# A change to a kernel

A Trainium2 kernel in raw Bass. Each change is traced through the code before it is run; then its result is given, and at the end why.

## The inputs

From the reference program:

~~~python
kernel_name = 'mk_flamingo_gated_d1_seqx_r2_ab2b24'
~~~

The reference program's inputs, by name, type and shape:

~~~text
x: float32 [4, 1024, 512]
ctx_1024: float32 [4, 1024, 512]
mask_BxS2_ik0: int32 [4, 1024]
g_xattn: float32 [1]
g_ffn: float32 [1]
L0_xattn_Wq: float32 [512, 512]
L0_xattn_bq: float32 [512]
L0_xattn_Wk: float32 [512, 512]
L0_xattn_bk: float32 [512]
L0_xattn_Wv: float32 [512, 512]
L0_xattn_bv: float32 [512]
L0_xattn_Wo: float32 [512, 512]
L0_xattn_bo: float32 [512]
L0_ffn_W1: float32 [2048, 512]
L0_ffn_b1: float32 [2048]
L0_ffn_W2: float32 [512, 2048]
L0_ffn_b2: float32 [512]
~~~

## The kernel

This version passes the check below. Parts that the changes do not touch are left out, as marked.

~~~python
from contextlib import ExitStack
import concourse.bass as bass
from concourse import mybir
F32 = mybir.dt.float32
F16 = mybir.dt.float16
BF16 = mybir.dt.bfloat16
I32 = mybir.dt.int32
ALU = mybir.AluOpType
ACT = mybir.ActivationFunctionType
AX = mybir.AxisListType
RMAX = bass.bass_isa.ReduceOp.max
P = 128
B, S, D, H, DK, F = 4, 1024, 512, 16, 32, 2048
TOK = B * S
DC = D // P
FC = F // P
HALF = 512
GH = P // DK
# ... lines 19 to 25 stand in the diff
SM_SCALE = float(DK) ** -0.5
MAX_ROW = 64.0
BIAS_ROWS = 6
BIAS_Q, BIAS_K = 32768.0, 28768.0
MAGIC = 12582912.0
def hold(eng, semaphore, value, passed):
    eng.wait_ge(semaphore, value)
    eng.sem_inc(passed, 1)
def ffn_piece(d, b, s):
    return d["W2T"].rearrange("(q c p) e -> q p c e", c=DC, p=P)[b] if s else d["W1T"].rearrange("(q p) f -> q p f", p=P)[b]
def stage_project(nc, d, k):
    with ExitStack() as ctx:
        sb = lambda n, s, t: ctx.enter_context(nc.sbuf_tensor(n, s, t))
        sem = lambda n: ctx.enter_context(nc.semaphore(n))
# ... lines 40 to 45 stand in the diff
        m_in = sb("mask_in", [P, 2, HALF], I32)
        keep = sb("keep", [P, HALF], F32)
        stats = sb("ln_stats", [P, 4, 6], F32)
        mv = sb("ln_mean_var", [P, 4, 2], F32)
        std = sb("ln_std", [P, 4], F32)
        rstd = sb("ln_rstd", [P, 4], F32)
        xn = sb("xn", [P, 4, D], F32)
        xh = sb("xnT_hi", [P, DC, HALF], F16)
        xl = sb("xnT_lo", [P, DC, HALF], F16)
        kf = sb("k_f32", [P, 4, HALF], F32)
        km = sb("k_kept", [P, 4, HALF], F32)
        qf = sb("q_f32", [P, 4, HALF], F32)
        row_keep = vf[0:B, 1, 2:4].rearrange("p t e -> p (t e)")
        row_mask = row_keep.bitcast(I32)
        key_rows = vf[0:B, 1, 0:2].rearrange("p t e -> p (t e)").bitcast(F16).rearrange("p (i s) -> p i s", i=2)
        parts = k.w_int[:].rearrange("p i n -> p (i n)").bitcast(F16).rearrange("p (i s e t) -> p i s e t", i=4, s=2, e=4)
        kh, kl, qh, ql = (parts[:, i] for i in range(4))
        tp = [ctx.enter_context(nc.psum_tensor(f"xn_turned{i}", [P, HALF], F32)) for i in range(2)]
        RING = 6
        pj = [ctx.enter_context(nc.psum_tensor(f"proj{i}", [P, HALF], F32)) for i in range(RING)]
        x_loaded, c_loaded, m_loaded, w_loaded = ([sem(f"{n}_loaded{i}") for i in range(2)] for n in ("x", "ctx", "mask", "ffn_w"))
        w_topped = sem("ffn_w_topped")
        stats_done, aggr_done, std_ready, rstd_ready = sem("stats_done"), sem("aggr_done"), sem("std_ready"), sem("rstd_ready")
        xn_ready, keep_ready = sem("xn_ready"), sem("keep_ready")
        turned, xh_ready, xl_ready = sem("xn_turned"), sem("xnT_hi_ready"), sem("xnT_lo_ready")
        ch_ready, cl_ready = sem("ctxT_hi_ready"), sem("ctxT_lo_ready")
# ... lines 72 to 79 stand in the diff
        consts_done, fill_done, gate_ready = sem("constants_done"), sem("row_constants_done"), sem("gate_ready")
        row_step, rows_out = sem("key_row_step"), sem("key_rows_stored")
        block = ctx.enter_context(nc.Block())
        def chunks(eng, chunk):
            chunk(0, 1, False)
            with eng.Fori(1, B - 1) as b:
                for s in range(2):
                    chunk(b, s, False)
            chunk(B - 1, 0, False)
            chunk(B - 1, 1, True)
        OUT = 12
        STORES = 8
        @block.sync
        def _(sp):
            def load(b, s, first=False):
                n = 2 * b + s
                if not first:
                    hold(sp, cl_ready, n + 1, sp_passed)
                    sp.dma_start(c_in[:, s], d["ctxT"][b].rearrange("(c p) t -> p c t", p=P)[:, :, s * HALF:(s + 1) * HALF]).then_inc(c_loaded[s], 16)
                    hold(sp, xn_ready, 4 * (n + 1), sp_passed)
                    sp.dma_start(x_in[:, s], d["x"][b].rearrange("(h t p) e -> h p t e", h=2, p=P)[s]).then_inc(x_loaded[s], 16)
                hold(sp, keep_ready, n + 1, sp_passed)
# ... lines 102 to 118 stand in the diff
            weight = lambda i, name: sp.dma_start(raw[:, i], d[name].rearrange("(c p) e -> p c e", p=P)).then_inc(w_in[i], 16)
            weight(0, "WkT")
            sp.dma_start(c_in[:, 0], d["ctxT"][0].rearrange("(c p) t -> p c t", p=P)[:, :, 0:HALF]).then_inc(c_loaded[0], 16)
            weight(1, "WvT")
            sp.dma_start(x_in[:, 0], d["x"][0].rearrange("(h t p) e -> h p t e", h=2, p=P)[0]).then_inc(x_loaded[0], 16)
            weight(2, "WqT")
            weight(3, "WoT")
            load(0, 0, first=True)
            with sp.Fori(0, B - 1) as b:
                load(b, 1)
                store(b, 0)
                load(b + 1, 0)
                store(b, 1)
            load(B - 1, 1)
            store(B - 1, 0)
            for s in range(2):
                sp.wait_ge(stored[s], 16 * STORES * 2)
            sp.wait_ge(w_topped, 2 + 2 * B)
# ... lines 137 to 146 stand in the diff
            pool.sem_inc(ch_ready, 1)
            step = sem("pool_step")
            n_step = 0
            def chain(ins):
                nonlocal n_step
                ins.then_inc(step, 1)
                n_step += 1
                pool.wait_ge(step, n_step)
            for i, g in enumerate((d["g_xattn"], d["g_ffn"])):
                pool.dma_start(gate[:, i:i + 1], g.rearrange("(o e) -> o e", o=1).to_broadcast([P, 1])).then_inc(gate_in, 16)
            pool.dma_start(row_mask, d["mask"]).then_inc(mask_in, 16)
            nc.gpsimd.memset(k.ones[:], 1.0)
            nc.gpsimd.memset(k.ones_rows[:], 1.0)
            nc.gpsimd.memset(k.eps[:], EPS)
# ... lines 161 to 166 left out
            pool.sem_inc(consts_done, 1)
# ... lines 168 to 182 left out
            def parts(b, s):
                n = 2 * b + s
                pool.wait_ge(c_loaded[s], 16 * (b + 1))
                hold(pool, projected, OUT * n + 8, pool_passed)
                nc.gpsimd.tensor_copy(ch[:, s], c_in[:, s]).then_inc(ch_ready, 1)
                pool.wait_ge(ch_ready, n + 1)
                for c in range(DC):
                    last = nc.gpsimd.tensor_tensor(cl[:, s, c], c_in[:, s, c], ch[:, s, c], ALU.subtract)
                last.then_inc(cl_ready, 1)
# ... lines 192 to 204 left out
        def _(pe):
            pe.sem_inc(projected, 2 * OUT)
            pe.sem_inc(turned, 2 * DC)
            def product(n, j, lh, ll, rh, rl):
                pe.wait_ge(evacuated, OUT * n + j + 1 + OUT - RING)
                for c in range(DC):
                    for part, (a, w) in enumerate(((lh, rh), (lh, rl), (ll, rh))):
                        last = nc.tensor.matmul(pj[j % RING][:], a(c), w(c), start=(c == 0 and part == 0),
                                                stop=(c == DC - 1 and part == 2))
                last.then_inc(projected, 1)
            def turn(n, c):
                pe.wait_ge(xl_ready, DC * n + c + 1 + 2)
                for i in range(4):
                    last = nc.tensor.transpose(tp[c % 2][:, i * P:(i + 1) * P], xn[:, i, c * P:(c + 1) * P], k.id32[:])
                last.then_inc(turned, 1)
            pe.wait_ge(consts_done, 1)
# ... lines 221 to 237 left out
                        if t < 3:
                            turn(n, t + 1)
                    pe.wait_ge(lo_done, 3)
                    pe.wait_ge(xl_ready, DC * (n + 2))
                    for e in range(4):
                        sl = slice(e * P, e * P + P)
                        product(n, 8 + e, lambda c: k.wh[:, 2, c, sl], lambda c: k.wl[:, 2, c, sl],
                                lambda c: xh[:, c], lambda c: xl[:, c])
        @block.scalar
        def _(act):
            act.sem_inc(evacuated, OUT)
            for s in range(2):
                act.sem_inc(stored[s], 16 * STORES)
            def deviation(n):
# ... lines 252 to 262 stand in the diff
                    nc.scalar.activation(kf[:, e], pj[e % RING][:], ACT.Identity, scale=1 / W_UP,
                                         bias=k.bk[:, e:e + 1]).then_inc(evacuated, 1)
                def high(c):
                    act.wait_ge(turned, DC * (n + 2) + c + 1)
                    if c == 0:
                        act.wait_ge(projected, OUT * (n + 1) + OUT)
                    nc.scalar.copy(xh[:, c], tp[c % 2][:]).then_inc(xh_ready, 1)
                for t in range(4):
                    act.wait_ge(projected, OUT * (n + 2) + 5 + t)
                    if t == 0:
                        act.wait_ge(stored[s], 16 * STORES * (b + 1))
# ... lines 274 to 279 stand in the diff
                        high(t + 1)
                    if head and t == 0:
                        high_weight(2)
                    if head and t == 3:
                        high_weight(3)
# ... lines 285 to 290 stand in the diff
                    act.wait_ge(projected, OUT * (n + 2) + 9 + e)
                    act.wait_ge(q_lo, 4 * n + e + 1)
                    nc.scalar.activation(qf[:, e], pj[(8 + e) % RING][:], ACT.Identity, scale=1 / W_UP,
                                         bias=k.bq[:, e:e + 1]).then_inc(evacuated, 1)
            for dst, src in ((k.bk, d["bk"]), (k.bq, d["bq"])):
                act.dma_start(dst[:], src.rearrange("(c p) -> p c", p=P), allow_slow_non_contiguous=True).then_inc(cols_in, 16)
            def high_weight(i):
                act.wait_ge(w_in[i], 16)
                nc.scalar.activation(k.wh[:, i], raw[:, i], ACT.Copy, scale=W_UP).then_inc(hi_done, 1)
# ... lines 300 to 305 stand in the diff
            chunks(act, chunk)
        @block.vector
        def _(dve):
            dve.sem_inc(xn_ready, 8)
            dve.sem_inc(w_topped, 2)
            dve.sem_inc(keep_ready, 2)
            dve.sem_inc(xl_ready, DC)
            dve.sem_inc(km_ready, 4)
# ... lines 314 to 320 stand in the diff
                    nc.vector.bn_stats(stats[:, t], x_in[:, s, t]).then_inc(stats_done, 1)
# ... lines 322 to 327 stand in the diff
                dve.wait_ge(std_ready, n + 1)
                nc.vector.reciprocal(rstd[:], std[:]).then_inc(rstd_ready, 1)
                dve.wait_ge(rstd_ready, n + 2)
                dve.wait_ge(turned, DC * (n + 2))
                for t in range(4):
                    nc.vector.tensor_scalar(xn[:, t], x_in[:, s, t], mv[:, t, 0:1], rstd[:, t:t + 1],
                                            ALU.subtract, ALU.mult).then_inc(xn_ready, 1)
            def chunk(b, s, last, head=False):
                n = 2 * b + s
                dve.wait_ge(keep_ready, n + 3)
                dve.wait_ge(stored[s], 16 * STORES * (b + 1))
                def keys(e):
                    dve.wait_ge(evacuated, OUT * (n + 1) + e + 1)
                    dve.wait_ge(k_lo, 4 * n + e + 1)
# ... lines 342 to 348 left out
                    nc.vector.tensor_tensor(xl[:, c], tp[c % 2][:], xh[:, c], ALU.subtract).then_inc(xl_ready, 1)
                if head:
                    low(0)
                    low(1)
                    keys(0)
                    low_weight(2)
                    low(2)
                    low(3)
                    for e in range(1, 4):
                        keys(e)
                    low_weight(3)
                else:
                    for e in range(4):
                        keys(e)
# ... lines 363 to 369 stand in the diff
                    dve.wait_ge(evacuated, OUT * (n + 1) + 9 + e)
                    nc.vector.tensor_copy(qh[:, s, e], qf[:, e]).then_inc(q_hi, 1)
                    dve.wait_ge(q_hi, 4 * n + e + 1)
                    nc.vector.tensor_tensor(ql[:, s, e], qf[:, e], qh[:, s, e], ALU.subtract).then_inc(q_lo, 1)
            def low_weight(i):
                dve.wait_ge(hi_done, i + 1)
                nc.vector.scalar_tensor_tensor(out=k.wl[:, i], in0=raw[:, i], scalar=W_UP, in1=k.wh[:, i],
                                               op0=ALU.mult, op1=ALU.subtract).then_inc(lo_done, 1)
            low_weight(0)
            dve.wait_ge(mask_in, 16)
            nc.vector.tensor_scalar(row_keep, row_mask, 0, None, ALU.not_equal).then_inc(row_step, 1)
            dve.wait_ge(first_ch_ready, 1)
            nc.vector.tensor_tensor(cl[:, 0], c_in[:, 0], ch[:, 0], ALU.subtract).then_inc(cl_ready, 1)
# ... lines 383 to 394 stand in the diff
            nc.vector.tensor_scalar(k.bo[:], k.bo[:], k.gate[:, 0:1], None, ALU.mult)
            nc.vector.tensor_scalar(k.b2[:], k.b2[:], k.gate[:, 1:2], None, ALU.mult)
            nc.vector.tensor_scalar(k.gate_up[:], k.gate[:, 0:1], 1 / W_UP, None, ALU.mult)
            chunks(dve, chunk)
STACK_LOADS = 7 + GH
def load_stacks(sp, d, k, q, ks, t, loaded):
    part = lambda name: d[name].rearrange("t (h p) s -> t p h s", p=DK)[t]
    for i, name in enumerate(("QH", "QH", "QL")):
        sp.dma_start(q[i * DK:(i + 1) * DK], part(name)).then_inc(loaded, 16)
    for i, name in enumerate(("KH", "KL", "KH")):
        sp.dma_start(ks[i * DK:(i + 1) * DK], part(name)).then_inc(loaded, 16)
    sp.dma_start(q[3 * DK:P], k.q_rows[:]).then_inc(loaded, 16)
    for h in range(GH):
        sp.dma_start(ks[3 * DK:P, h], d["key_rows"][t]).then_inc(loaded, 16)
def stage_attend(nc, d, k):
    with ExitStack() as ctx:
        out = OutputBuffers(nc, ctx, k)
        sb = lambda n, s, t: ctx.enter_context(nc.sbuf_tensor(n, s, t))
        sem = lambda n: ctx.enter_context(nc.semaphore(n))
        KP = KT // 2
        STEPS = 2 * KP
        SU = STEPS * GH
        MU = GH * S // P
        RING = 3
        NB = 3
        BLOCKS = HALF // DK
        stacks = k.w_int[:].rearrange("p i n -> p (i n)").bitcast(F16).rearrange("p (i h s) -> p i h s", i=4, h=GH)
        qs = [k.qs0, stacks[:, 0], stacks[:, 1]]
        ks = [k.ks0, stacks[:, 2], stacks[:, 3]]
        v = [sb(f"v{i}", [P, KT, P], F32) for i in range(NB)]
        prob = k.x2[:, 0:16].rearrange("p (s h j) e -> p s h j e", s=2, h=GH)
# ... lines 426 to 432 left out
        on = sb("o_norm", [P, HALF], F32)
        oh = sb("o_hi", [P, 2, HALF], F16)
        ol = sb("o_lo", [P, 2, HALF], F16)
        ring = [ctx.enter_context(nc.psum_tensor(f"ring{i}", [P, 2, HALF], F32)) for i in range(RING)]
        oacc = ctx.enter_context(nc.psum_tensor("o_acc", [P, HALF], F32))
        dacc = ctx.enter_context(nc.psum_tensor("sum_acc", [P, HALF], F32))
        banks = [r[:, j] for r in ring for j in range(2)] + [oacc[:], dacc[:]]
        loaded = [sem(f"group_loaded{i}") for i in range(NB)]
# ... lines 441 to 449 left out
        block = ctx.enter_context(nc.Block())
        LOADS = STACK_LOADS + 1
# ... lines 452 to 455 left out
        def units(step):
            count, out = {"S": 0, "M": 0, "V": 0}, []
            for kind in STEP:
                i = count[kind]
                count[kind] += 1
                if kind == "S":
                    out.append(("S", GH * step + i))
                elif kind == "M":
                    m = GH * step + i
# ... lines 465 to 469 left out
                else:
                    out.append(("V", (step - 1, i)))
            return out
        FULL = [u for s in range(STEPS) for u in units(s)]
        RINGED = [u for u in FULL if u[0] != "V"]
        PREPARE = [("M", i) for i in range(MU // 2)] + [("X", 0)] + [("M", i) for i in range(MU // 2, AHEAD)]
        FROM = -len(PREPARE) % RING
        assert len(RINGED) % RING == 0 and OWN <= GH * TURN_OWN and OWN + MU // 2 <= GH * TURN_NEXT
        def head_and_tile(i):
            half, i = divmod(i, MU // 2)
            h, q = divmod(i, KT // 2)
            return h, half * KT // 2 + q
# ... lines 482 to 485 left out
        def _(sp):
            def load(t, buf):
                if t >= 2:
                    sp.wait_ge(scores_done, SU * t)
                if t == 0:
                    sp.sem_inc(loaded[0], 16 * STACK_LOADS)
                else:
                    load_stacks(sp, d, k, qs[buf], ks[buf], t, loaded[buf])
                if t >= 2:
                    sp.wait_ge(pv_done, STEPS * (t - 1) + 2)
                sp.dma_start(v[buf][:], d["V"][t]).then_inc(loaded[buf], 16)
            def max_rows(t, buf, x):
                sp.wait_ge(xt_copied, 2 * t + x + 1)
                cols = slice(x * HALF, (x + 1) * HALF)
                for h in range(GH):
                    sp.dma_start(qs[buf][3 * DK:P, h, cols], xt[h * XR:(h + 1) * XR, cols]).then_inc(rows_landed[x], 16)
            def body(t, u, buf, first, prepare):
                if t + 2 < GROUPS:
                    load(t + 2, (buf + 2) % NB)
                max_rows(t, buf, 1)
                if not first:
                    store(t - 1, 1)
                if prepare:
                    max_rows(t + 1, (buf + 1) % NB, 0)
                else:
                    for s in range(2):
                        sp.wait_ge(o_stored[s], 32 * (GROUPS // B + 1))
                        out.load_o(sp, d, 0, s)
                store(t, 0)
            def store(t, hf):
                sp.wait_ge(ol_ready, 2 * t + hf + 1)
                cols = slice(hf * HALF, (hf + 1) * HALF)
# ... lines 518 to 523 stand in the diff
            max_rows(0, 0, 0)
            steps(sp, body)
            store(GROUPS - 1, 1)
            out.sync(nc, sp, d, k, o_stored)
        @block.tensor
        def _(pe):
            def after(kind, i, t):
                if kind == "S":
                    pe.wait_ge(exp_done, SU * (t + 1) + i + 1)
                elif kind == "M":
                    pe.wait_ge(max_done, MU * (t + 1) + i + 1)
                elif kind == "N":
                    pe.wait_ge(max_done, MU * t + i + 1)
                elif kind == "X":
# ... lines 538 to 540 left out
            def maximum(slot, i, buf):
                h, q = head_and_tile(i)
                for j in range(2):
                    for c in range(0, P, DK):
                        last = nc.tensor.matmul(ring[slot][c:c + DK, j], qs[buf][:, h, q * P + c:q * P + c + DK],
                                                ks[buf][:, h, j * HALF:(j + 1) * HALF], tile_position=(0, c), start=True, stop=True)
                last.then_inc(max_scored, 1)
            def turn(slot, x, t):
                pe.wait_ge(e_ready, 2 * t + x + 1)
                for j in range(4):
                    for c in range(0, P, DK):
                        last = nc.tensor.matmul(ring[slot][c:c + DK, 0, j * P:(j + 1) * P], k.extra[:, 4 * x + j, c:c + DK], k.id16[:],
                                                tile_position=(0, c), start=True, stop=True)
                last.then_inc(x_turned, 1)
            def product(s, part, t, buf):
                hf, kp = divmod(s, KP)
                if part < 2:
                    kt = 2 * kp + part
                    if part == 0:
                        pe.wait_ge(exp_done, SU * (t + 1) + GH * (s + 1))
                        if kp == 0:
                            pe.wait_ge(o_taken, 2 * t + hf)
                    for h in range(GH):
                        last = nc.tensor.matmul(oacc[h * DK:(h + 1) * DK], v[buf][:, kt, h * DK:(h + 1) * DK], prob[:, s % 2, h, part],
                                                tile_position=(0, h * DK), start=(kt == 0), stop=(kt == KT - 1))
                    if kt == KT - 1:
                        last.then_inc(o_summed, 1)
                else:
                    pe.wait_ge(pair_done, SU * t + GH * (s + 1))
                    if kp == 0:
                        pe.wait_ge(sums_taken, 2 * t + hf)
                    for h in range(GH):
                        last = nc.tensor.matmul(dacc[h * DK:(h + 1) * DK], k.ones[:], pair[:, s % 2, h],
                                                tile_position=(0, h * DK), start=(kp == 0), stop=(kp == KP - 1))
                    last.then_inc(pv_done, 1)
            def body(t, u, buf, first, prepare):
                at = 0
                seen = [(kind, i, t - 1) for kind, i in (PREPARE if first else RINGED)[-RING:]]
                for kind, i in FULL:
                    if kind == "V":
# ... lines 581 to 583 left out
                        elif not first:
# ... lines 585 to 592 left out
                    if kind == "S":
                        s, h = divmod(i, GH)
                        hf, kp = divmod(s, KP)
                        if kp == 0 and h == 0:
                            pe.wait_ge(rows_landed[hf], 16 * GH * (t + 2))
                        for j in range(2):
                            kt = 2 * kp + j
                            for c in range(0, P, DK):
                                last = nc.tensor.matmul(ring[slot][c:c + DK, j], ks[buf][:, h, kt * P + c:kt * P + c + DK],
                                                        qs[buf][:, h, hf * HALF:(hf + 1) * HALF], tile_position=(0, c), start=True, stop=True)
                        last.then_inc(scores_done, 1)
                    elif kind == "M":
                        if i == 0:
                            pe.wait_ge(loaded[(buf + 1) % NB], 16 * LOADS * (u + 1 + (buf + 1) // NB))
                        maximum(slot, i, (buf + 1) % NB)
                    elif kind == "N":
                        maximum(slot, i, buf)
                    else:
# ... lines 611 to 617 stand in the diff
                    pe.wait_ge(max_done if before == "M" else xt_copied, j + 1)
                if kind == "M":
# ... lines 620 to 625 stand in the diff
            pe.wait_ge(exp_done, SU * (GROUPS + 1))
            out.tensor(nc, pe, k, banks, {6: (o_taken, 2 * GROUPS), 7: (sums_taken, 2 * GROUPS)})
        @block.gpsimd
        def _(pool):
            def body(t, u, buf, first, prepare):
                for i in range(SU):
                    s, h = divmod(i, GH)
                    pool.wait_ge(exp_done, SU * (t + 1) + i + 1)
                    nc.gpsimd.tensor_tensor(pair[:, s % 2, h], prob[:, s % 2, h, 0], prob[:, s % 2, h, 1], ALU.add).then_inc(pair_done, 1)
            out.weight_maximum(nc, pool)
            for i in range(2):
                pool.wait_ge(x_loaded[i], 16)
                add_output_bias(nc, k, i)
            steps(pool, body)
            out.gpsimd(nc, pool, k)
        @block.scalar
        def _(act):
            def copy_rows(slot, x, t):
                act.wait_ge(rows_landed[x], 16 * GH * (t + 1))
                act.wait_ge(x_turned, 2 * (t + 1) + x + 1)
                nc.scalar.copy(xt[:, x * HALF:(x + 1) * HALF], ring[slot][:, 0]).then_inc(xt_copied, 1)
            def minus_max(half, t):
                act.wait_ge(max_done, MU * t + (half + 1) * MU // 2)
                act.wait_ge(x_turned, 2 * t + half + 1)
                tiles = slice(half * KT // 2, (half + 1) * KT // 2)
                ex = k.extra[:].rearrange("p q (h r) -> p h r q", r=XR)
                nc.scalar.activation(ex[:, :, 0, tiles], mraw[:, half * MU // 2:(half + 1) * MU // 2].rearrange("p (h q) -> p h q", h=GH),
# ... lines 653 to 664 left out
            def body(t, u, buf, first, prepare):
                at = 0
                for kind, i in FULL:
                    if kind == "V" or (kind in "MX" and not prepare):
# ... lines 669 to 671 left out
                    if kind == "S":
                        s, h = divmod(i, GH)
# ... lines 674 to 685 left out
                        if (s, h) == (0, 3) and not first:
# ... lines 687 to 689 left out
                        if (s, h) == (3, 0) and not first:
# ... lines 691 to 694 left out
            for x in range(2):
                act.sem_inc(rows_landed[x], 16 * GH)
            for n, (kind, i) in enumerate(PREPARE):
# ... lines 698 to 705 left out
        def _(dve):
            def maximum(slot, i, t):
                half, at = divmod(i, MU // 2)
                dve.wait_ge(max_scored, MU * t + i + 1)
                if at == 0 and t > 0:
                    dve.wait_ge(e_ready, 2 * t + half - 1)
# ... lines 712 to 723 left out
            def normalize(hf, t):
                n = 2 * t + hf
                dve.wait_ge(rec_ready, n + 1)
                dve.wait_ge(o_taken, n + 1)
                dve.wait_ge(oh_ready, n)
                nc.vector.tensor_tensor(on[:], osum[:], rec[:], ALU.mult).then_inc(on_ready, 1)
# ... lines 730 to 735 left out
            AFTER = {(1, 0): sums_out, (2, 0): invert, (2, 2): normalize, (3, 2): low}
            def body(t, u, buf, first, prepare):
# ... lines 738 to 740 left out
                for s in range(STEPS):
                    m = 0
                    for kind, i in units(s):
                        if kind == "V":
# ... lines 745 to 755 left out
                        if kind in "MN" and (s % KP, m - 1) in AFTER:
# ... lines 757 to 759 left out
                            elif not first:
# ... lines 761 to 767 left out
            for n, (kind, i) in enumerate(PREPARE):
# ... lines 769 to 771 left out
            for piece in (sums_out, invert, normalize, low):
                piece(1, GROUPS - 1)
            out.vector(nc, dve, k, banks)
def load_x(eng, d, k, b, s, loaded):
    eng.dma_start(k.xb[s], d["x"][b].rearrange("(h t p) e -> h p t e", h=2, p=P)[s]).then_inc(loaded, 16)
def add_output_bias(nc, k, s):
    return nc.gpsimd.tensor_tensor(k.xb[s], k.xb[s], k.bo[:].rearrange("p (o e) -> p o e", o=1).to_broadcast([P, 4, D]), ALU.add)
class OutputBuffers:
    def __init__(self, nc, ctx, k):
        sb = lambda n, s, t: ctx.enter_context(nc.sbuf_tensor(n, s, t))
        sem = lambda n: ctx.enter_context(nc.semaphore(n))
        TILES = TOK // P
        self.oh, self.ol = k.wh[:, 0:GH // 2], k.wl[:, 0:GH // 2]
# ... lines 785 to 790 left out
        self.spare = sb("table_spare", [P, 1], F32)
# ... lines 792 to 798 left out
        self.through = ctx.enter_context(nc.sbuf_tensor("ln2_passed_through", [P, 2, D], BF16))
        self.summed, self.mean_ready, self.squared = sem("ln2_summed"), sem("ln2_mean_ready"), sem("ln2_squared")
    def load_o(self, sp, d, b, s):
        cols = slice(s * HALF, (s + 1) * HALF)
        groups = lambda name: d[name].rearrange("(b g) p t -> b p g t", g=GH)[b]
# ... lines 804 to 832 left out
    def tensor(self, nc, pe, k, banks, free):
        pe.sem_inc(self.projected, 8)
        for b in range(B):
            for s in range(2):
                n = 2 * b + s
                pe.wait_ge(self.o_in[s], 32 * (b + 1))
                for t in range(4):
# ... lines 840 to 842 left out
                    for g in range(GH):
                        a, al = self.oh[:, s, g, t * P:(t + 1) * P], self.ol[:, s, g, t * P:(t + 1) * P]
                        for part, (l, r) in enumerate(((a, k.wh), (a, k.wl), (al, k.wh))):
                            last = nc.tensor.matmul(banks[4 * s + t], l, r[:, 3, g], start=(g == 0 and part == 0),
                                                    stop=(g == GH - 1 and part == 2))
                    last.then_inc(self.projected, 1)
    def scalar(self, nc, act, d, k):
        out = k.w_int[:].rearrange("p i (b n) -> p i b n", b=B)
        nc.scalar.activation(self.spare[:], k.eps[:], ACT.Sqrt)
# ... lines 852 to 867 left out
        nc.scalar.activation(std(0), var(0), ACT.Sqrt, scale=1.0 / D, bias=k.eps[:, 0:1]).then_inc(self.std_ready, 1)
        act.wait_ge(self.aggr_done, TOK // P // 2)
        nc.scalar.activation(std(2), var(2), ACT.Sqrt, bias=k.eps[:, 0:1]).then_inc(self.std_ready, 1)
        nc.scalar.activation(self.spare[:], k.eps[:], ACT.Gelu)
# ... lines 872 to 888 left out
    def vector(self, nc, dve, k, banks):
        stats, mv, ext, std = self.stats, self.mv, self.ext, self.std
        for n in range(2 * B):
# ... lines 892 to 897 left out
            def statistics(t):
                dve.wait_ge(self.x2_ready, 4 * (n + 2) + t + 1)
                if t == 2 and n > 0:
                    dve.wait_ge(self.aggr_done, 2 * n)
                nc.vector.bn_stats(stats[:, t], k.x2[:, 4 * n + t]).then_inc(self.stats_done, 1)
            def extrema(t, many):
                dve.wait_ge(self.x2_ready, 4 * (n + 2) + t + many)
                for m, op in enumerate((ALU.max, ALU.min)):
# ... lines 906 to 911 left out
            if n < 2 * B - 1:
                for t in range(4):
                    residual(t)
                for t in range(2, 4):
                    statistics(t)
                extrema(0, 4)
                aggregate()
            else:
                for t in range(4):
                    residual(t)
                    if t >= 2:
                        statistics(t)
# ... lines 924 to 934 left out
        for m, op in enumerate((ALU.add, ALU.subtract)):
            nc.vector.tensor_tensor(k.top2[:, :, m], ext[:, m], k.shift2[:], op)
def stage_up(nc, d, k):
    with ExitStack() as ctx:
        sb = lambda n, s, t: ctx.enter_context(nc.sbuf_tensor(n, s, t))
        sem = lambda n: ctx.enter_context(nc.semaphore(n))
        TILES, TC = TOK // P, TOK // S
        PER = TILES // TC
        UNITS = TC * FC
        NG, NX, NQ = 8, 8, 2
# ... lines 945 to 950 left out
        RING = 4
        ring = [ctx.enter_context(nc.psum_tensor(f"hid{i}", [P, 2, HALF], F32)) for i in range(RING)]
        odd_scaled = sem("first_odd_tiles_scaled")
        first_scaled, first_rounded, first_quantized = sem("first_tiles_scaled"), sem("first_tiles_rounded"), sem("first_tiles_quantized")
        coef_ready, scaled, clipped = sem("scale_shift_ready"), sem("x_scaled"), sem("x_clipped")
        rounded, quantized = sem("x_rounded"), sem("x_quantized")
        xq_turned, copied = sem("xq_turned"), sem("xq_copied")
        multiplied, gelu_done, top_step = sem("hidden_multiplied"), sem("gelu_done"), sem("extrema_done")
        stored = [sem(f"gelu_stored{i}") for i in range(NG)]
        block = ctx.enter_context(nc.Block())
        SPLIT = 4
        FLOW = [("T", i) for i in range(PER // 2)]
        for u in range(SPLIT):
            FLOW += [("A", u), ("T", PER // 2 + u)]
        for u in range(UNITS):
            FLOW.append(("B" if u < SPLIT else "H", u))
            if u % 2 and PER + u // 2 < TILES:
                FLOW.append(("T", PER + u // 2))
# ... lines 969 to 978 stand in the diff
            for u in range(STORED):
                sp.wait_ge(gelu_done, done("H", u))
                sp.dma_start(d["G"][u // FC][u % FC], gelu(u)).then_inc(stored[u % NG], 16)
            for i in range(NG):
                sp.wait_ge(stored[i], 16 * STORED // NG)
        @block.gpsimd
        def _(pool):
            def bias(c):
                x2 = k.x2[:, 4 * c:4 * (c + 1)]
                nc.gpsimd.tensor_tensor(x2, x2, k.b2[:].rearrange("p (o e) -> p o e", o=1).to_broadcast([P, 4, D]), ALU.add)
            def scale(i):
                if i - NX < PER:
                    pool.wait_ge(first_quantized, i - NX + 1)
                else:
# ... lines 993 to 1015 left out
        def _(dve):
# ... lines 1017 to 1027 left out
            for r, (half, first, n) in enumerate(HALVES):
                dve.wait_ge(gelu_done, done(half, first + n - 1))
                run = g[:, first:first + n, 0:HALF] if half == "A" else g[:, first:first + n, HALF:S]
                nc.vector.tensor_reduce(k.toph[:, r, 0:1], run, AX.XY, ALU.max)
                nc.vector.tensor_reduce(k.toph[:, r, 1:2], run, AX.XY, ALU.min, negate=True).then_inc(top_step, 1)
            for r, (first, n) in enumerate(RUNS, len(HALVES)):
                dve.wait_ge(gelu_done, done("H", first + n - 1))
                run = g[:, first % NG:first % NG + n] if first < STORED else k.kept[:, first - STORED:first - STORED + n]
# ... lines 1036 to 1039 left out
        def _(pe):
            par.across(nc, pe, k, turned, spread)
            for n, (kind, i) in enumerate(FLOW):
# ... lines 1043 to 1049 left out
                if kind == "T":
# ... lines 1051 to 1054 left out
                    for c in range(DC):
                        last = nc.tensor.transpose(out[:, 0].bitcast(BF16)[:, c * P:(c + 1) * P], xq[:, i % NQ, c * P:(c + 1) * P], k.idb[:])
                    last.then_inc(xq_turned, 1)
                    continue
                tc, m = divmod(i, FC)
                if m == 0:
                    pe.wait_ge(copied, PER // 2 if kind == "A" else PER * (tc + 1))
                for j in {"A": (0,), "B": (1,), "H": (0, 1)}[kind]:
                    for c in range(DC):
                        last = nc.tensor.matmul(out[:, j], k.w_int[:, 0, c * F + m * P:c * F + (m + 1) * P],
                                                xqT[:, tc % 2, c, j * HALF:(j + 1) * HALF],
                                                start=(c == 0), stop=(c == DC - 1))
                last.then_inc(multiplied, 1)
        @block.scalar
        def _(act):
# ... lines 1070 to 1081 left out
            for n, (kind, i) in enumerate(FLOW):
# ... lines 1083 to 1093 left out
                if i % 2 == 0 and kind != "A":
                    take_off(PER + i // 2)
                act.wait_ge(multiplied, done(kind, i))
                if NG <= i < STORED:
                    act.wait_ge(top_step, run_of(i - NG) + 1)
                    act.wait_ge(stored[i % NG], 16 * (i // NG))
                cols = {"A": slice(0, HALF), "B": slice(HALF, S), "H": slice(0, S)}[kind]
                nc.scalar.activation(gelu(i)[:, cols], src[:].rearrange("p j t -> p (j t)")[:, cols], ACT.Gelu,
                                     bias=k.b1[:, i % FC:i % FC + 1], scale=par.both).then_inc(gelu_done, 1)
class Params:
    def __init__(self, nc, ctx, name):
        sb = lambda n, s: ctx.enter_context(nc.sbuf_tensor(f"{name}_{n}", s, F32))
        self.top, self.all, self.par = sb("top", [P, 2]), sb("top_all", [P, 2]), sb("par", [P, 8])
        self.diag = ctx.enter_context(nc.sbuf_tensor(f"{name}_top_diagonal", [2, 2], F32))
        self.column = ctx.enter_context(nc.sbuf_tensor(f"{name}_top_column", [2, 1], F32))
        self.top_ready = ctx.enter_context(nc.semaphore(f"{name}_top_ready"))
        self.top_turned = ctx.enter_context(nc.semaphore(f"{name}_top_turned"))
        self.diag_ready = ctx.enter_context(nc.semaphore(f"{name}_top_diagonal_ready"))
        self.all_ready = ctx.enter_context(nc.semaphore(f"{name}_top_all_ready"))
        self.step = ctx.enter_context(nc.semaphore(f"{name}_params_step"))
# ... lines 1114 to 1144 left out
def stage_down(nc, d, k):
    with ExitStack() as ctx:
        sb = lambda n, s, t: ctx.enter_context(nc.sbuf_tensor(n, s, t))
        sem = lambda n: ctx.enter_context(nc.semaphore(n))
        CH = 2 * B
        Q = 4
        NQ = FC // Q
        PIECES = CH * NQ
        NG = 4
# ... lines 1154 to 1157 left out
        banks = [ctx.enter_context(nc.psum_tensor(f"down{i}", [P, D], F32)) for i in range(8)]
# ... lines 1159 to 1173 left out
        block = ctx.enter_context(nc.Block())
        @block.sync
        def _(sp):
            for at, (n, q) in enumerate(LOADED):
# ... lines 1178 to 1186 left out
        def _(pool):
            for c, n in enumerate(CHUNKS[:-1]):
# ... lines 1189 to 1235 left out
        def _(pe):
            par.across(nc, pe, k, turned, spread)
            for c in range(CH):
                for i in range(FC):
# ... lines 1240 to 1244 left out
                    for t in range(4):
                        last = nc.tensor.matmul(banks[4 * (c % 2) + t][:], hq[:, c % 2, m, t * P:(t + 1) * P],
                                                k.w_int[:, 1, m * D:(m + 1) * D], start=(i == 0), stop=(i == FC - 1))
                last.then_inc(multiplied, 1)
def build(nc, d):
# ... lines 1250 to 1252 left out
    with ExitStack() as ctx:
        sb = lambda n, s, t: ctx.enter_context(nc.sbuf_tensor(n, s, t))
# ... lines 1255 to 1259 left out
        k.eps = sb("eps", [P, 1], F32)
# ... lines 1261 to 1265 left out
        k.x2 = sb("x2", [P, TOK // P, D], F32)
        k.w_int = sb("ffn_w_int", [P, 2, DC * F], BF16)
        with ExitStack() as attention:
            sa = lambda n, s, t: attention.enter_context(nc.sbuf_tensor(n, s, t))
            k.wh, k.wl = sa("w_hi", [P, 4, DC, D], F16), sa("w_lo", [P, 4, DC, D], F16)
            k.ch, k.cl = sa("ctxT_hi", [P, 2, DC, HALF], F16), sa("ctxT_lo", [P, 2, DC, HALF], F16)
            k.xb = [t[:].rearrange("p s c t -> p (s c t)").bitcast(F32).rearrange("p (t e) -> p t e", e=D) for t in (k.ch, k.cl)]
            with ExitStack() as inner:
                si = lambda n, s, t: inner.enter_context(nc.sbuf_tensor(n, s, t))
                k.bq, k.bk, k.bv = si("bq_cols", [P, DC], F32), si("bk_cols", [P, DC], F32), si("bv_cols", [P, GROUPS], F32)
                k.id16 = si("identity_f16", [P, P], F16)
                k.ones = si("ones", [P, DK], F32)
                k.x_in, k.c_in = (k.x2[:, 8 * i:8 * (i + 1)].rearrange("p (s t) e -> p s t e", s=2) for i in range(2))
                k.qs0, k.ks0 = (k.x2[:, 24 + 4 * i:28 + 4 * i].rearrange("p t e -> p (t e)").bitcast(F16).rearrange("p (h s) -> p h s", h=GH)
# ... lines 1280 to 1285 stand in the diff
        k.toph = sb("gelu_extrema", [P, TOPS, 2], F32)
        stage_up(nc, d, k)
        stage_down(nc, d, k)
_SCRATCH = {"QH": ((GROUPS, P, S), F16), "QL": ((GROUPS, P, S), F16), "KH": ((GROUPS, P, S), F16), "KL": ((GROUPS, P, S), F16),
            "V": ((GROUPS, P, KT, P), F32), "key_rows": ((GROUPS, XR, S), F16), "OH": ((GROUPS, P, S), F16),
            "OL": ((GROUPS, P, S), F16), "G": ((TOK // S, FC, P, S), F32)}
def kernel(**inputs):
    import numpy as np
    import concourse.bacc as bacc
    from concourse.bass_utils import run_bass_kernel_spmd
    a = {n: np.asarray(v) for n, v in inputs.items()}
    layout = {
        "x": a["x"], "ctxT": a["ctx_1024"].transpose(0, 2, 1), "mask": a["mask_BxS2_ik0"],
        "g_xattn": a["g_xattn"], "g_ffn": a["g_ffn"],
# ... lines 1300 to 1314 left out
~~~

## The check

Each version is built for the chip and then run in the instruction-level simulator with its race detector on. The run must end, and the outputs must be finite and agree with the reference within bounds. A version can fail by a data race, a semaphore race, a deadlock, NaN or inf, wrong values, a read of memory that it has not written, or a refusal by the build. The simulator fills memory that was never written with NaN and refuses most reads of bytes that still belong to an earlier tile.

## Change 1, to the kernel above

~~~diff
--- before.py
+++ after.py
@@ -19,7 +19,7 @@
 GROUPS = B * H // GH
 KT = S // P
 KEPT = 8
-TOPS = 21
+TOPS = 24
 XR = P - 3 * DK
 W_UP = 64.0
 EPS = 1e-5
@@ -40,6 +40,7 @@
         x_in, c_in, ch, cl = k.x_in, k.c_in, k.ch, k.cl
         raw = k.w_int[:].rearrange("p i n -> p (i n)").bitcast(F32).rearrange("p (i c e) -> p i c e", i=4, c=DC)
         any_kept = sb("any_kept", [B, 1], F32)
+        spare = sb("root_table_spare", [P, 1], F32)
         gate = sb("gate_raw", [P, 2], F32)
         vf = k.x2[:, 16:24].rearrange("p (s t) e -> p s t e", s=2)
         w_raw = k.x2[:, 24:32].rearrange("p (s n) e -> p s (n e)", s=2)
@@ -72,8 +73,7 @@
         projected, evacuated = sem("projected"), sem("evacuated")
         sp_passed, dve_passed, pool_passed = sem("sp_passed"), sem("dve_passed"), sem("pool_passed")
         km_ready, k_hi, k_lo, q_hi, q_lo = sem("k_kept_ready"), sem("k_hi_ready"), sem("k_lo_ready"), sem("q_hi_ready"), sem("q_lo_ready")
-        stored = [sem(f"parts_stored{i}") for i in range(2)]
-        group_loaded = sem("group0_loaded")
+        stored, group_loaded = k.parts_stored, k.group0_loaded
         w_in = [sem(f"weight_loaded{i}") for i in range(4)]
         hi_done, lo_done, first_ch_ready = sem("weight_hi_done"), sem("weight_lo_done"), sem("first_ctx_hi_ready")
         cols_in, gate_in, rows_in, mask_in = sem("bias_cols_loaded"), sem("gate_loaded"), sem("bias_rows_loaded"), sem("row_mask_loaded")
@@ -102,17 +102,18 @@
                 sp.dma_start(m_in[:, s], d["mask"].rearrange("(b o) t -> b o t", o=1)[b][:, s * HALF:(s + 1) * HALF].to_broadcast([P, HALF])).then_inc(m_loaded[s], 16)
                 hold(sp, w_topped, n + 1, sp_passed)
                 sp.dma_start(w_raw[:, s] if s == 0 else w_raw[:, s].rearrange("p (c e) -> p c e", e=D), ffn_piece(d, b, s)).then_inc(w_loaded[s], 16)
-            def store(b, s):
+            def store(b, s, last=False):
                 n = 2 * b + s
                 cols = slice(s * HALF, (s + 1) * HALF)
                 groups = lambda name: d[name].rearrange("(b g) p t -> b p g t", g=GH)[b]
                 hold(sp, k_lo, 4 * (n + 2), sp_passed)
                 sp.dma_start(groups("KH")[:, :, cols], kh[:, s]).then_inc(stored[s], 16)
                 sp.dma_start(groups("KL")[:, :, cols], kl[:, s]).then_inc(stored[s], 16)
-                hold(sp, evacuated, OUT * (n + 1) + 8, sp_passed)
-                for t in range(4):
-                    sp.dma_start(d["V"].rearrange("(b g) p k e -> b k p g e", g=GH)[b][4 * s + t],
-                                 vf[:, s, t].rearrange("p (g e) -> p g e", g=GH)).then_inc(stored[s], 16)
+                if not last:
+                    hold(sp, evacuated, OUT * (n + 1) + 8, sp_passed)
+                    for t in range(4):
+                        sp.dma_start(d["V"].rearrange("(b g) p k e -> b k p g e", g=GH)[b][4 * s + t],
+                                     vf[:, s, t].rearrange("p (g e) -> p g e", g=GH)).then_inc(stored[s], 16)
                 hold(sp, q_lo, 4 * (n + 2), sp_passed)
                 sp.dma_start(groups("QH")[:, :, cols], qh[:, s]).then_inc(stored[s], 16)
                 sp.dma_start(groups("QL")[:, :, cols], ql[:, s]).then_inc(stored[s], 16)
@@ -137,10 +138,7 @@
             sp.wait_ge(rows_out, 16 * 3 * B)
             sp.wait_ge(fill_done, 1)
             load_stacks(sp, d, k, k.qs0, k.ks0, 0, group_loaded)
-            store(B - 1, 1)
-            for s in range(2):
-                sp.wait_ge(stored[s], 16 * STORES * (B + 1))
-            sp.wait_ge(group_loaded, 16 * STACK_LOADS)
+            store(B - 1, 1, True)
         @block.gpsimd
         def _(pool):
             pool.sem_inc(cl_ready, 2)
@@ -252,11 +250,14 @@
                 act.wait_ge(aggr_done, 4 * (n + 1))
                 act.wait_ge(rstd_ready, n + 1)
                 nc.scalar.activation(std[:], mv[:, :, 1], ACT.Sqrt, bias=k.eps[:, 0:1]).then_inc(std_ready, 1)
+            def store_v(b, s, n, t):
+                act.wait_ge(evacuated, OUT * (n + 1) + 5 + t)
+                act.dma_start(d["V"].rearrange("(b g) p k e -> b k p g e", g=GH)[b][4 * s + t],
+                              vf[:, s, t].rearrange("p (g e) -> p g e", g=GH)).then_inc(stored[s], 16)
             def chunk(b, s, last, head=False):
                 n = 2 * b + s
                 for e in range(4):
                     if head and e == 3:
-                        act.wait_ge(consts_done, 1)
                         deviation(0)
                     act.wait_ge(projected, OUT * (n + 2) + e + 1)
                     act.wait_ge(km_ready, 4 * n + e + 1)
@@ -274,6 +275,8 @@
                         if s == 1:
                             act.wait_ge(rows_out, 16 * 3 * B)
                     nc.scalar.activation(vf[:, s, t], pj[(4 + t) % RING][:], ACT.Copy, scale=1 / W_UP).then_inc(evacuated, 1)
+                    if last and t > 0:
+                        store_v(b, s, n, t - 1)
                     if t == 0:
                         high(0)
                     if t < 3:
@@ -285,6 +288,8 @@
                 if head:
                     act.wait_ge(gate_in, 32)
                     nc.scalar.activation(k.gate[:], gate[:], ACT.Tanh).then_inc(gate_ready, 1)
+                if last:
+                    store_v(b, s, n, 3)
                 if not last:
                     deviation(n + 1)
                 for e in range(4):
@@ -300,6 +305,8 @@
             high_weight(0)
             act.wait_ge(c_loaded[0], 16)
             nc.scalar.copy(ch[:, 0], c_in[:, 0]).then_inc(first_ch_ready, 1)
+            act.wait_ge(consts_done, 1)
+            nc.scalar.activation(spare[:], k.eps[:], ACT.Sqrt)
             high_weight(1)
             act.wait_ge(cols_in, 32)
             chunk(0, 0, False, True)
@@ -314,7 +321,7 @@
             dve.sem_inc(k_lo, 4)
             dve.sem_inc(rstd_ready, 1)
             dve.sem_inc(q_lo, 4)
-            def layer_norm(b, s):
+            def statistics(b, s):
                 n = 2 * b + s
                 dve.wait_ge(x_loaded[s], 16 * (b + 1))
                 for t in range(4):
@@ -322,6 +329,8 @@
                 hold(dve, stats_done, 4 * (n + 1), dve_passed)
                 for t in range(4):
                     nc.vector.bn_aggr(mv[:, t], stats[:, t]).then_inc(aggr_done, 1)
+            def normalize(b, s):
+                n = 2 * b + s
                 dve.wait_ge(m_loaded[s], 16 * (b + 1))
                 dve.wait_ge(km_ready, 4 * (n + 1))
                 nc.vector.tensor_scalar(keep[:], m_in[:, s], 0, None, ALU.not_equal).then_inc(keep_ready, 1)
@@ -363,7 +372,8 @@
                     for c in range(DC):
                         low(c)
                 if not last:
-                    layer_norm(b + s, 1 - s)
+                    statistics(b + s, 1 - s)
+                    normalize(b + s, 1 - s)
                 dve.wait_ge(w_loaded[s], 16 * (b + 1))
                 nc.vector.tensor_reduce(k.w_top[:, s, bass.ds(b, 1)], w_raw[:, s], AX.X, ALU.max, apply_absolute_value=True).then_inc(w_topped, 1)
                 for e in range(4):
@@ -383,12 +393,13 @@
             dve.wait_ge(row_step, 1)
             nc.vector.tensor_reduce(any_kept[:], row_keep, AX.X, ALU.max).then_inc(row_step, 1)
             dve.wait_ge(row_step, 2)
+            low_weight(1)
+            statistics(0, 0)
             nc.vector.tensor_scalar(key_rows[:, 0], row_keep, MAX_ROW, any_kept[:, 0:1], ALU.mult, ALU.mult)
+            normalize(0, 0)
             nc.vector.tensor_scalar(row_keep, row_keep, BIAS_K, -BIAS_K, ALU.mult, ALU.add).then_inc(row_step, 1)
             dve.wait_ge(row_step, 3)
             nc.vector.tensor_scalar(key_rows[:, 1], row_keep, any_kept[:, 0:1], None, ALU.mult).then_inc(row_step, 1)
-            low_weight(1)
-            layer_norm(0, 0)
             chunk(0, 0, False, True)
             dve.wait_ge(rows_in, 16 * 7)
             dve.wait_ge(gate_ready, 1)
@@ -518,6 +529,8 @@
                 sp.dma_start(d["OH"][t][:, cols], oh[:, hf]).then_inc(o_stored[hf], 16)
                 sp.dma_start(d["OL"][t][:, cols], ol[:, hf]).then_inc(o_stored[hf], 16)
             load(0, 0)
+            for s in range(2):
+                sp.wait_ge(k.parts_stored[s], 16 * (KT // 2) * (B + 1))
             load(1, 1)
             for i in range(2):
                 load_x(sp, d, k, 0, i, x_loaded[i])
@@ -611,7 +624,7 @@
                         turn(slot, i, t + (kind == "X"))
             pe.sem_inc(pv_done, STEPS + 2)
             pe.sem_inc(scores_done, 2 * SU)
-            pe.wait_ge(loaded[0], 16 * LOADS)
+            pe.wait_ge(k.group0_loaded, 16 * STACK_LOADS)
             for n, (kind, i) in enumerate(PREPARE):
                 if n >= RING:
                     before, j = PREPARE[n - RING]
@@ -620,6 +633,7 @@
                     maximum((n + FROM) % RING, i, 0)
                 else:
                     turn((n + FROM) % RING, i, 0)
+            pe.wait_ge(loaded[0], 16 * LOADS)
             steps(pe, body)
             for part in range(3):
                 product(STEPS - 1, part, GROUPS - 1, (GROUPS - 1) % NB)
@@ -969,10 +983,10 @@
         done = lambda kind, u: u + 1 if kind == "A" else SPLIT + u + 1
         STORED = UNITS - KEPT
         gelu = lambda u: g[:, u % NG] if u < STORED else k.kept[:, u - STORED]
-        RUNS = [(u, 4) for u in range(SPLIT, STORED, 4)] + [(u, 2) for u in range(STORED, UNITS - 2, 2)] + [(UNITS - 2, 1), (UNITS - 1, 1)]
-        HALVES = [("A", 0, 2), ("A", 2, 2), ("B", 0, SPLIT)]
+        RUNS = [(SPLIT, 1), (SPLIT + 1, 1), (SPLIT + 2, 2)] + [(u, 4) for u in range(SPLIT + 4, STORED, 4)] + [(u, 2) for u in range(STORED, UNITS - 2, 2)] + [(UNITS - 2, 1), (UNITS - 1, 1)]
+        HALVES = [(half, first, 2) for half in "AB" for first in range(0, SPLIT, 2)]
         assert len(HALVES) + len(RUNS) == TOPS
-        run_of = lambda u: len(HALVES) - 1 if u < SPLIT else len(HALVES) + next(r for r, (first, n) in enumerate(RUNS) if first <= u < first + n)
+        run_of = lambda u: SPLIT // 2 + u // 2 if u < SPLIT else len(HALVES) + next(r for r, (first, n) in enumerate(RUNS) if first <= u < first + n)
         turned, spread = ring[0][0:2, 0, 0:P], ring[1][:, 0, 0:2]
         @block.sync
         def _(sp):
@@ -1280,6 +1294,8 @@
                                 for i in range(2))
                 k.q_rows = si("query_row_consts", [XR, GH, S], F16)
                 k.extra = si("minus_max_cols", [P, KT, GH * XR], F16)
+                k.parts_stored = [inner.enter_context(nc.semaphore(f"parts_stored{i}")) for i in range(2)]
+                k.group0_loaded = inner.enter_context(nc.semaphore("group0_loaded"))
                 stage_project(nc, d, k)
                 stage_attend(nc, d, k)
         k.kept = sb("gelu_kept", [P, KEPT, S], F32)
~~~

### Trace

1. The hunks, in diff order.
- TOPS 21 to 24, which sizes `k.toph`.
- New `spare` [P,1] F32 in `stage_project`.
- `stored` and `group_loaded` become `k.parts_stored` and `k.group0_loaded`.
- `store(b, s, last)`: the final call skips the four V stores on SP.
- The end of the SP block loses the waits on `stored` (16*STORES*(B+1)) and on `group_loaded`.
- Scalar: `store_v`, called in the last chunk; the `consts_done` wait moves earlier, with a Sqrt into `spare`.
- Vector: `layer_norm` is split into `statistics` and `normalize`; the opening order changes.
- `stage_attend` SP: waits on `k.parts_stored` between `load(0, 0)` and `load(1, 1)`.
- `stage_attend` PE: waits `k.group0_loaded` before PREPARE and `loaded[0]` after it.
- `stage_up`: RUNS, HALVES, `run_of`.
- `build`: the three semaphores are made in `inner`.

2. TOPS. SPLIT=4, UNITS=4*16=64, STORED=64-8=56. HALVES = (A,0,2),(A,2,2),(B,0,2),(B,2,2), four. RUNS = 3 + range(8,56,4)=12 + range(56,62,2)=3 + 2 = 20. 4+20=24, so the assert holds. `run_of(0)`=2, which is the B half of units 0 and 1; `run_of(3)`=3. At i=8 the scalar engine waits `top_step` >= 3, after A0, A2 and B0, so slot 0 has been reduced in both halves. The reduction at r=2 needs `done("B",1)`=6, met long before H 8. For u=4, `run_of`=4; for u=6 and 7 it is 6. Runs stay inside the eight slots (4, 5, 6-7, 0-3). No cycle and no early overwrite.

3. Space. `toph` grows by 3*2*4=24 bytes and `spare` holds 4 bytes per partition. Growth is small.

4. `spare` and the early Sqrt. It reads `k.eps`, written by Pool before `pool.sem_inc(consts_done, 1)`, and `act.wait_ge(consts_done, 1)` precedes it. `deviation(0)` comes later on the same engine, so it inherits that wait. Could Pool's constants need something from the scalar engine after this point? The printed Pool lines up to `pool.sem_inc(consts_done, 1)` wait only on their own `step`; lines 161 to 166 are left out. Nothing printed closes a cycle.

5. Vector opening. Order is now `low_weight(1)`, `statistics(0,0)`, `key_rows[:, 0]`, `normalize(0,0)`, the `row_keep` rescale. `normalize` waits `std_ready` >= 1, given by `deviation(0)` at e==3 of the scalar head chunk. To reach it, the scalar engine evacuates e=0..2, with `km_ready` pre-raised by 4 covering 1..3. PE's products need weight 0 and context parts, both produced before `normalize`. `rstd_ready` is pre-raised by 1. `m_loaded[0]` comes from SP after `keep_ready` >= 1, pre-raised by 2. `any_kept` is read after `row_step` >= 2. `row_keep` is read by `key_rows[:, 0]` before its rescale, as earlier. `keep` is a separate buffer. No deadlock appears.

6. `store_v`. `evacuated` starts at OUT=12; chunk n brings e=0..3 to 12(n+1)+4, and V tile t to 12(n+1)+5+t. For n=7, t=0 the wait is 12*8+5=101, raised exactly by the evacuation of tile 0. The DMA is issued from the scalar queue, a legal issuer, and the wait covers that tile's write. Increment count: SP adds KH, KL, QH, QL and the scalar engine adds four V, so `stored[1]` still gains 8*16=128 for its last chunk.

7. The values of `parts_stored`. The pre-raise is 16*STORES=128. Each of B=4 batches adds 128 per s. Final value: 128*5=640. The removed wait asked `16 * STORES * (B + 1)` = 16*8*5 = 640. The new one asks `16 * (KT // 2) * (B + 1)`. KT = S // P = 1024/128 = 8, so KT//2=4 and the threshold is 16*4*5 = 320. Is 320 perhaps the proper total for what remains? No: the pre-raise and the eight stores per chunk are unchanged.

8. When is 320 met? In the last batch (b=3), both the scalar and vector chunks wait `stored[s]` >= 16*8*4 = 512 before producing the new parts. So before any store of batch 3 is issued, the semaphore is already at 512. The wait for 320 therefore covers none of the last 128 increments of either semaphore.

9. Does anything overwrite what those stores read? `parts` views `k.w_int` as (i s e t), 4096 F16 per i: kh, kl, qh, ql = i 0..3. `stacks` views the same bytes as (i h s), also 4*1024=4096 per i; `qs[1]`=stacks 0, `ks[1]`=stacks 2, which are the bytes of kh and qh. SP's last acts in `stage_project` are QH from `qh[:, 1]` and QL from `ql[:, 1]`, with no completion wait after them. In `stage_attend`, SP issues `load(0, 0)` (only V into `v[0]`; no stack write), passes the 320 waits, then `load(1, 1)`. That calls `load_stacks` with `sp.dma_start(ks[i * DK:(i + 1) * DK], part(name))`, writing partitions 0-95 of i=2, heads 0..3, while `qh[:, 1]` is heads 2 and 3 of the same bytes.

10. Could the queue order save it? Both DMAs come from SP. The Trainium skill's DMA page says that two DMAs through the same engine are not ordered in completion, and that the completion semaphore is the ordering available. On one SDMA engine a later completion implies that the earlier one has finished reading; nothing orders transfers across the 16 engines. The block's end could be an engine barrier, but no wait of 640 is left in the printed lines.

11. The DRAM side. Groups 12..15 read QH, KH and V of batch 3 in `load(t, buf)`. Their loads wait on `scores_done` and `pv_done`, not on `parts_stored` at 640. So the V reads also lack an edge from the last V stores, those by the scalar queue. Group 0 and 1 reads are of batch 0, covered by `sp.wait_ge(stored[s], 16 * STORES * 2)` = 256.

12. The remaining places. PE waits `k.group0_loaded` at 16*STACK_LOADS = 16*11, all of it raised by `load_stacks(..., group_loaded)`; PREPARE maxima use only qs0 and ks0. `loaded[0]` is pre-raised by 16*11 and V adds 16, reaching 16*LOADS before `steps`. That closes. The semaphores live in `inner`, across both stages.

13. Weighing. The only fault found is the 320 threshold, half of the 640 needed. It is certain on every schedule, because 512 is already reached. Its first effect is the write of `ks[1]` and `qs[1]` over bytes that the final QH and KH stores read, followed by V reads of batch 3 without an edge from the last V stores. The values might even come out right by timing, but the race detector should report the unordered pair. The forecast is a data race on `k.w_int` between the last part stores and the group 1 stack loads.

Verdict before the run: it fails with a data race (chance of passing: 4 in 100).

### Result

The version failed with a data race.

~~~text
RaceCondition: Single-core race (core 0)
WRITE(ffn_w_int) without proper synchronization with prior op READ(ffn_w_int) that updates parts_stored0 to 528, but this WRITE only waited on parts_stored0 >= 512. Both are SDMA packets (numbered per (queue, engine) ring, over the whole run, in the order their producers registered them): prior is packets on HWDGE queue of SP (qSPDynamicHW) engines 0,1,2,3,4,5,6,7,8,9,10,11,12,13,14,15 (#84 on engine 0); current is packets on HWDGE queue of SP (qSPDynamicHW) engines 0,1,2,3,4,5,6,7,8,9,10,11,12,13,14,15 (#108 on engine 0): the two DMAs spray these bytes over their engines differently (or the s [cut]
Prior Instruction I-227 :  SP DMACopy out=[dt.float16@scratch_KH_set+1572864:[[1024, 128], [131072, 4], [1, 512]]] in=[dt.float16@ffn_w_int_set:[[16384, 128], [512, 4], [1, 512]]] queue=qSPDynamicHW mode=Copy oob_is_err=True cce_op=AluOpType.bypass single_packet=False ant_dge_precooked=True  update:S[parts_stored0]+=16
Current Instruction I-1902 :  SP DMACopy wait:S[parts_stored1]>=320 out=[dt.float16@ffn_w_int_set:[[16384, 32], [1024, 4], [1, 1024]]] in=[dt.float16@scratch_QH_set+131072:[[1024, 32], [32768, 4], [1, 1024]]] queue=qSPDynamicHW mode=Copy oob_is_err=True cce_op=AluOpType.bypass single_packet=False ant_dge_precooked=True  update:S[group_loaded1]+=16
~~~

## Trying a fix

Steps 7 to 9 found it: 320 demands half of 640. The message's prior is KH's batch-3 store from kh[:, 0], raising parts_stored0 to 528; its current op writes the same bytes through qs[1], guarded only by 512. The repair counts all eight stores per chunk, pre-raise included.

~~~diff
--- before.py
+++ after.py
@@ -531,5 +531,5 @@
             load(0, 0)
             for s in range(2):
-                sp.wait_ge(k.parts_stored[s], 16 * (KT // 2) * (B + 1))
+                sp.wait_ge(k.parts_stored[s], 16 * (KT // 2 + 4) * (B + 1))
             load(1, 1)
             for i in range(2):
~~~

The wait becomes 16 * 8 * 5 = 640 on each semaphore, reached only when every part and V store has landed. The four V stores moved to the scalar queue are still counted, so it can be met. It orders both `load(1, 1)` and the later batch 3 reads. The remaining risk is a hidden fault in the delayed `loaded[0]` wait, the new `HALVES` and `RUNS`, or left-out lines; the printed counts there close. Chance of passing: 90 in 100.

The patched version passed the check.

The run confirms that with the wait at 640 nothing else in change 1 fails the check; the patched version was not run on a chip. The patch cures the fault, since `16 * (KT // 2 + 4) * (B + 1)` is the full count of both semaphores. It gives up the overlap of the last part stores with `load(1, 1)`, and keeps `load(0, 0)` ahead of the wait. The hunks named as remaining risks were not tested alone.

## Why change 1 failed

The rule comes from the Trainium skill's DMA page: a DMA's full semaphore count shows that all its data has landed, and nothing orders DMAs across the 16 engines. Within one ring a later packet's write does come after an earlier packet's read, but the message says that these two DMAs spray the shared bytes over their engines differently, so the common SP queue does not order them. Before change 1, the wait for `16 * STORES * (B + 1)` at the end of the SP block in `stage_project` protected these bytes and the scratch tensors. On a chip a store could likewise send out overwritten parts; whether timing would expose it is not run.

The trace in hindsight. Steps 7 and 8 decided it, and they hold. Step 9 found the shared bytes. It worked out the pair `qh[:, 1]` against `ks[1]`, while the message names `kh[:, 0]` against `qs[1]`, which step 9 also lists as overlapping and step 13 includes.

Step 11's missing edge for the batch 3 V reads has the same cause. The patched version does not have it, since SP there waits for 640 before any later load.

Step 4 rested partly on left-out Pool lines and step 5 on left-out PE lines. Step 10's remark about a barrier at the block's end was a guess. The patched version settles the doubts of steps 2 to 6 and 12 for the simulator only.

To carry over. When a final DMA wait moves to another stage and its constant is rewritten from other names, recompute it as the pre-raise plus every increment that the wait has to cover, and compare it with the count that earlier waits already guarantee. Nothing may overwrite the bytes that those DMAs read, or read what they wrote, unless that wait or another ordering comes first.
